# A change to a kernel

A Trainium2 kernel in Tile for eight cores. Each change is traced through the code before it is run; then its result is given, and at the end why.

## The inputs

From the reference program:

~~~python
kernel_name = 'mk_xattn_ffn_d2_seqx_r8_2553f0'
~~~

The reference program's inputs, by name, type and shape, before any split over the cores:

~~~text
x: bfloat16 [16, 64, 256]
ctx_512: bfloat16 [16, 64, 64]
L0_ffn_router_w: bfloat16 [8, 256]
L0_ffn_gate_w: bfloat16 [8, 512, 256]
L0_ffn_up_w: bfloat16 [8, 512, 256]
L0_ffn_down_w: bfloat16 [8, 256, 512]
L1_xattn_Wq: bfloat16 [2048, 256]
L1_xattn_w_kc_q: bfloat16 [16, 128, 192]
L1_xattn_w_kc_kv: bfloat16 [16, 128, 64]
L1_xattn_W_qr: bfloat16 [16, 192, 64]
L1_xattn_W_kr: bfloat16 [16, 64, 64]
L1_xattn_Wo: bfloat16 [256, 2048]
L1_ffn_weight: bfloat16 [256, 256]
L1_ffn_scale: bfloat16 [256]
L1_ffn_expert_masks: bfloat16 [32, 256, 256]
L1_ffn_router_w: bfloat16 [32, 256]
~~~

## The kernel

This version passes the check below. Parts that the changes do not touch are left out, as marked.

~~~python
import numpy as np
from concourse import mybir
F = mybir.dt.float32
B = mybir.dt.bfloat16
H = mybir.dt.float16
ALU = mybir.AluOpType
ACT = mybir.ActivationFunctionType
AX = mybir.AxisListType
EPS = 1e-5
RND = 1536.0
I16 = mybir.dt.int16
C8 = ("core_a", "core_b", "hbm")
GROUPS = [list(range(8))]
def input_shard_spec():
    return {
        "x": (C8, None, None),
        "ctx_512": (C8, None, None),
        "L0_ffn_gate_w": (C8, None, None),
        "L0_ffn_up_w": (C8, None, None),
        "L0_ffn_down_w": (C8, None, None),
        "L1_xattn_Wq": (C8, None),
        "L1_xattn_w_kc_q": (C8, None, None),
        "L1_xattn_w_kc_kv": (C8, None, None),
        "L1_xattn_W_qr": (C8, None, None),
        "L1_xattn_W_kr": (C8, None, None),
        "L1_xattn_Wo": (None, C8),
        "L1_ffn_expert_masks": (C8, None, None),
    }
def _tables():
    ident = np.eye(128, dtype=np.float16)
    sel = np.zeros((128, 2, 2, 2, 64), np.float16)
    for kk in range(4):
        for half in range(2):
            for g in range(4):
                sel[32 * kk + kk * 8 + half * 4 + g, half, g // 2, g % 2, :] = 1
    s32 = np.arange(64, dtype=np.float32)
    def rope(dim):
        inv = (1.0 / 10000.0 ** (np.arange(0, dim, 2, dtype=np.float32) / dim)).astype(np.float32)
        f = s32[:, None] * inv[None, :]
        return np.repeat(np.sin(f), 2, axis=-1), np.repeat(np.cos(f), 2, axis=-1)
    sq, cq = rope(192)
    sk, ck = rope(64)
    c2 = np.zeros((128, 128), np.float16)
    c2[0:64, 0:64] = ck
    c2[64:128, 0:64] = ck
    sk2 = sk.copy()
    sk2[:, :32] *= -1
    c2[0:64, 64:128] = sk2
    c2[64:128, 64:128] = sk2
    rq = np.zeros((96, 2, 2, 2, 2, 64), np.float16)
    rq[:, 0, :, 0] = cq[:, :96].T[:, None, None, :]
# ... lines 52 to 58 stand in the diff
        with tc.sbuf_pool(name="sb", bufs=1) as p, tc.sbuf_pool(name="wk", bufs=3) as wk, \
                tc.psum_pool(name="pa", bufs=4) as pa, tc.psum_pool(name="pb", bufs=3) as pb, \
                tc.psum_pool(name="ph", bufs=1) as ph:
            ET = mybir.EngineType
            with tc.manual_schedule(engines={ET.PE, ET.DVE, ET.Activation, ET.Pool, ET.SP}):
                _emit(tc, ins, outs, p, wk, pa, pb, ph)
def _emit(tc, ins, outs, p, wk, pa, pb, ph):
# ... lines 66 to 75 stand in the diff
        cnt[0] += 1
        return p.tile(shape, dt, name=name, tag=f"{name}_{cnt[0]}")
    def w(shape, dt, name, tag=None):
        return wk.tile(shape, dt, name=name, tag=tag or name)
    def psA(shape, dt, name):
        return pa.tile(shape, dt, name=name, tag="A")
    def psB(shape, dt, name):
        return pb.tile(shape, dt, name=name, tag="B")
    def exchange(dst, stream):
        return tc.collective(replica_groups=GROUPS, shared_outs=[dst], sems=1, stream=stream)
    def send(cc, dst, src, kw=dict(repeat="R p f -> S p R f")):
        cc.remote_dma_broadcast_einops(dst, src, remote_sem=cc.sems[0], **kw)
        cc.wait_inc(cc.sems[0], 16, acquire=[dst])
    D = nc.sync.dma_start
    x = sb([128, 256], B, "x")
    D(out=x[:], in_=ins["x"][:].rearrange("b s d -> (b s) d"))
    ctx = sb([128, 2, 64], B, "ctx")
    cin = ins["ctx_512"][:].rearrange("b s d -> s b d")
    S.dma_start(out=ctx[0:64], in_=cin)
    identt = sb([128, 128], H, "ident")
    D(out=identt[:], in_=id_d[:])
    ident = identt[:]
    S.dma_start(out=ctx[64:128], in_=cin)
    wraw = {}
    for nm in ("gate", "up"):
        t = sb([128, 4, 256], B, nm + "_raw")
        D(out=t[:], in_=ins[f"L0_ffn_{nm}_w"][0].rearrange("(c p) d -> p c d", p=128))
        wraw[nm] = t
    sel = sb([128, 512], H, "sel")
    D(out=sel[:], in_=sel_d[:])
    wqr = sb([96, 2, 2, 64], B, "wqr")
    for half in range(2):
        D(out=wqr[:, half], in_=ins["L1_xattn_W_qr"][:, half * 96:(half + 1) * 96, :].rearrange("h q r -> q h r"))
    t = sb([128, 2, 512], B, "down_raw")
    D(out=t[:], in_=ins["L0_ffn_down_w"][0].rearrange("(c p) d -> p c d", p=128))
    wraw["down"] = t
    wkr = sb([64, 2, 64], B, "wkr")
    D(out=wkr[:], in_=ins["L1_xattn_W_kr"][:].rearrange("h d r -> d h r"))
    wq = sb([128, 2, 256], B, "wq")
    D(out=wq[:], in_=ins["L1_xattn_Wq"][:].rearrange("(h k) d -> k h d", k=128))
    kcq = sb([128, 2, 192], B, "kcq")
    D(out=kcq[:], in_=ins["L1_xattn_w_kc_q"][:].rearrange("h k q -> k h q"))
    kckv = sb([128, 2, 64], B, "kckv")
# ... lines 119 to 124 stand in the diff
    D(out=rw0[:], in_=ins["L0_ffn_router_w"][:])
    fw = sb([128, 2, 256], B, "fw")
    D(out=fw[:], in_=ins["L1_ffn_weight"][:].rearrange("(c p) i -> p c i", p=128))
    fsc = sb([128, 256], B, "fsc")
    D(out=fsc[:], in_=ins["L1_ffn_scale"][:].partition_broadcast(128))
    rw1 = sb([32, 256], B, "rw1")
    D(out=rw1[:], in_=ins["L1_ffn_router_w"][:])
    rot_t = sb([96, 2, 512], H, "rot_t")
    D(out=rot_t[:], in_=rq_d[:].rearrange("q (a n) -> q a n", a=2))
    msk = sb([128, 4, 2, 256], B, "msk")
    D(out=msk[:], in_=ins["L1_ffn_expert_masks"][:].rearrange("e (c p) i -> p e c i", p=128))
    hz = sb([128, 512], B, "hz")
    V.memset(hz[:], 0.0)
    hot = ph.tile([128, 512], F, name="hot", tag="hot")
    def heat(n):
        for _ in range(n):
            T.matmul(hot[:], lhsT=hz[:, 0:128], rhs=hz[:], start=True, stop=True)
    heat(6)
    nhalf = sb([128, 1], F, "nhalf")
    V.memset(nhalf[:], -0.5)
    ones = sb([128, 128], F, "ones")
    V.memset(ones[:], 1.0)
    nm = sb([128, 32], H, "nm")
    V.memset(nm[:], 0.0)
    ctxz = sb([64, 2, 2, 4, 4, 4, 8], H, "ctxz")
    V.memset(ctxz[:], 0.0)
    VB = sb([128, 2, 8, 2, 9], H, "VB")
    G.memset(VB[:], 0.0)
    G.memset(VB[0:64, :, :, 0, 8:9], 1.0)
    G.memset(VB[64:128, :, :, 1, 8:9], 1.0)
    warm = sb([128, 1], F, "warm")
# ... lines 156 to 162 stand in the diff
    cc = cc1.__enter__()
    st = sb([128, 6], F, "l0st")
    mv = sb([128, 2], F, "l0mv")
    V.bn_stats(st[:], x[:])
    V.bn_aggr(mv[:], st[:])
    ve0 = sb([128, 1], F, "ve0")
    V.tensor_scalar(ve0[:], mv[:, 1:2], EPS, None, ALU.add)
    rs0 = sb([128, 1], F, "rs0")
    G.tensor_tensor(rs0[:], ve0[:], nhalf[:], ALU.pow)
    for g in range(4):
        V.tensor_copy(ctxz[:, :, :, g, :, g].rearrange("t b h k d -> t (b h) k d"), ctx[0:64].rearrange("t b (h k d) -> t (b h) k d", h=2, k=4))
    KB = sb([128, 2, 2, 4, 64], H, "KB")
    kbp = [psB([128, 2, 4, 64], H, "kbp") for _ in range(2)]
    for half in range(2):
        for b in range(2):
            for g in range(4):
                T.transpose(kbp[half][:, b, g], ctxz[:, b, half, g].rearrange("t k g d -> t (k g d)"), ident[0:64, 0:64])
    G.tensor_copy(VB[0:64, :, :, 0, 0:8], ctx[0:64].rearrange("t b (k d) -> t b k d", k=8))
    G.tensor_copy(VB[64:128, :, :, 1, 0:8], ctx[64:128].rearrange("t b (k d) -> t b k d", k=8))
    q0 = sb([128, 256], H, "q0")
    V.tensor_scalar(q0[:], x[:], mv[:, 0:1], rs0[:], ALU.subtract, ALU.mult)
    S.copy(KB[:, 0], kbp[0][:])
    qT = sb([128, 2, 128], H, "qT")
    qp = psB([128, 2, 128], H, "qp")
    for half in range(2):
        T.transpose(qp[:, half], q0[:, half * 128:(half + 1) * 128], ident)
    heat(1)
    V.tensor_copy(KB[:, 1], kbp[1][:])
    V.tensor_copy(qT[:], qp[:])
    identb = sb([128, 128], B, "identb")
    G.tensor_copy(identb[:], ident)
    identf = sb([128, 128], F, "identf")
    G.tensor_copy(identf[:], ident)
    nident = sb([128, 128], B, "nident")
    G.tensor_scalar(nident[:], ident, -1.0, 0.0, ALU.mult, ALU.add)
    ck = c2[:, 0:64].unsqueeze(1).to_broadcast([128, 2, 64])
    t1 = sb([128, 2, 64], F, "t1")
    G.tensor_tensor(t1[:], ctx[:], ck, ALU.mult)
    t2 = sb([128, 2, 64], F, "t2")
    G.tensor_tensor(t2[:, :, 0:32], ctx[:, :, 32:64], c2[:, 64:96].unsqueeze(1).to_broadcast([128, 2, 32]), ALU.mult)
    G.tensor_tensor(t2[:, :, 32:64], ctx[:, :, 0:32], c2[:, 96:128].unsqueeze(1).to_broadcast([128, 2, 32]), ALU.mult)
    kvr = sb([128, 2, 64], H, "kvr")
    G.tensor_tensor(kvr[:], t1[:], t2[:], ALU.add)
    cols = sb([128, 3], F, "cols")
    def abs_sum(i, nmw):
        junk = w([128, 1024], B, "junk", "act")
        S.activation(junk[:], wraw[nmw][:].rearrange("p a c -> p (a c)"), ACT.Abs, accum_out=cols[:, i:i + 1])
    abs_sum(0, "gate")
    abs_sum(1, "up")
    Sb = [psA([128, 2, 4, 64], F, "s0") for _ in range(4)]
    for kk in range(4):
        for half in range(2):
            for b in range(2):
                T.matmul(Sb[kk][64 * b:64 * b + 64, half], lhsT=qT[32 * kk:32 * kk + 32, half, 64 * b:64 * b + 64],
                         rhs=KB[32 * kk:32 * kk + 32, half, b].rearrange("p g t -> p (g t)"), start=True, stop=True,
                         tile_position=(32 * kk, 64 * b))
    heat(5)
# ... lines 220 to 223 left out
    def mean_abs(c0, c1_):
        totp = psB([128, 3], F, "totp")
        T.matmul(totp[:, c0:c1_], lhsT=ones[:], rhs=cols[:, c0:c1_], start=True, stop=True)
        return totp
    def thresholds(totp, c0, c1_):
        V.tensor_scalar(bw[:, c0:c1_], totp[:, c0:c1_], 1.0 / 131072.0, EPS, ALU.mult, ALU.max)
        V.tensor_scalar(th[:, c0:c1_], bw[:, c0:c1_], 0.5, None, ALU.mult)
        V.tensor_scalar(nth[:, c0:c1_], bw[:, c0:c1_], -0.5, None, ALU.mult)
    for pr in range(2):
        for kk in (2 * pr, 2 * pr + 1):
            V.tensor_reduce(nm[:, kk * 8:kk * 8 + 8], Sb[kk][:].rearrange("p h g t -> p (h g) t"), axis=AX.X, op=ALU.max, negate=True)
        nm4 = sb([128, 4, 32], H, "nm4")
        V.tensor_copy(nm4[:], nm[:].unsqueeze(1).to_broadcast([128, 4, 32]))
        if pr == 1:
            totp01 = mean_abs(0, 2)
        nmp = psB([128, 128], H, "nmp")
        T.transpose(nmp[:], nm4[:].rearrange("p a c -> p (a c)"), ident)
        nmT = sb([128, 128], H, "nmT")
        V.tensor_copy(nmT[:], nmp[:])
        for kk in (2 * pr, 2 * pr + 1):
            st_ = psA([128, 4, 128], F, "s0")
            for hg in range(4):
                half, gp = hg // 2, hg % 2
                for b in range(2):
                    o_ = st_[:, hg, 64 * b:64 * b + 64]
                    T.matmul(o_, lhsT=KB[32 * kk:32 * kk + 32, half, b, 2 * gp:2 * gp + 2].rearrange("p g t -> p (g t)"),
                             rhs=qT[32 * kk:32 * kk + 32, half, 64 * b:64 * b + 64], start=True, stop=False,
                             tile_position=(32 * kk, 0))
                    T.matmul(o_, lhsT=sel[32 * kk:32 * kk + 32, hg * 128:(hg + 1) * 128],
                             rhs=nmT[32 * kk:32 * kk + 32, 64 * b:64 * b + 64], start=False, stop=True,
                             tile_position=(32 * kk, 0))
            S.activation(E0[:, kk], st_[:], ACT.Exp, scale=float(1.0 / np.sqrt(8.0)))
    tern = {}
    def compare(i, nmw):
        raw = wraw[nmw][:].rearrange("p a c -> p (a c)")
        pos = w([128, 1024], B, "pos", "rl")
        neg = w([128, 1024], B, "neg", "r2")
        V.tensor_scalar(pos[:], raw, th[:, i:i + 1], None, ALU.is_gt)
        V.tensor_scalar(neg[:], raw, nth[:, i:i + 1], None, ALU.is_lt)
        tern[nmw] = (pos, neg)
    wT = {}
    def transpose_weight(nmw):
        wt = sb([128, 1024], B, nmw + "T")
        pos, neg = tern[nmw]
        for j in range(2):
            wp = psB([128, 512], F, "wp")
            for c in range(4):
                if nmw != "down":
                    o = c * 256 + j * 128
                else:
                    o = (c % 2) * 512 + (j * 2 + c // 2) * 128
                T.matmul(wp[:, c * 128:(c + 1) * 128], lhsT=pos[:, o:o + 128], rhs=identb[:], start=True, stop=False)
                T.matmul(wp[:, c * 128:(c + 1) * 128], lhsT=neg[:, o:o + 128], rhs=nident[:], start=False, stop=True)
            S.copy(wt[:, j * 512:(j + 1) * 512], wp[:])
        wT[nmw] = wt
    thresholds(totp01, 0, 2)
    compare(0, "gate")
    compare(1, "up")
    op_ = psB([128, 16, 2, 9], F, "o0")
    for kk in range(4):
        for half in range(2):
            k = half * 4 + kk
            for gp in range(2):
                for b in range(2):
                    T.matmul(op_[64 * b:64 * b + 64, k * 2 + gp].rearrange("p a c -> p (a c)"),
                             lhsT=E0[:, kk, half * 2 + gp, 64 * b:64 * b + 64],
                             rhs=VB[:, b, k].rearrange("p a c -> p (a c)"), start=True, stop=True,
                             tile_position=(0, 64 * b))
    ov = op_[:].rearrange("p a g c -> p (a g) c")
    rc0 = sb([128, 32], F, "rc0")
    V.reciprocal(rc0[:], ov[:, :, 8])
    ao = sb([128, 32, 8], F, "ao")
    V.tensor_tensor(ao[:], ov[:, :, 0:8], rc0[:].unsqueeze(2).to_broadcast([128, 32, 8]), ALU.mult)
    def centre(a, b_, name):
        xs = sb([128, 256], F, name)
        sm_ = sb([128, 1], F, name + "sm")
        V.tensor_tensor_reduce(out=xs[:], in0=a, in1=b_, scale=1.0, scalar=0.0, op0=ALU.add, op1=ALU.add, accum_out=sm_[:])
# ... lines 301 to 314 stand in the diff
    transpose_weight("gate")
    xc = sb([128, 256], F, "xc")
    V.tensor_scalar(xc[:], x1[:], nmean[:], None, ALU.add)
    M1 = sb([128, 1], F, "M1")
    V.tensor_reduce(M1[:], xc[:], axis=AX.X, op=ALU.max, apply_absolute_value=True)
    rs1, rs1_fin = rstd(xc[:], "l1")
    rs1_fin()
    transpose_weight("up")
    abs_sum(2, "down")
    mcl = sb([128, 1], F, "mcl")
    V.tensor_scalar(mcl[:], M1[:], float(EPS * np.sqrt(EPS)), 1.0 / 127.0, ALU.max, ALU.mult)
    rcl = sb([128, 1], F, "rcl")
    V.reciprocal(rcl[:], mcl[:])
    xq = sb([128, 256], H, "xq")
    V.tensor_scalar(xq[:], xc[:], rcl[:], RND, ALU.mult, ALU.add)
    xqp = psB([128, 2, 128], H, "xqp")
    for half in range(2):
        T.transpose(xqp[:, half], xq[:, half * 128:(half + 1) * 128], ident)
    V.tensor_tensor(pay[:, 256:258].bitcast(F), mcl[:], rs1[:], ALU.mult)
    V.tensor_scalar(pay[:, 0:256].bitcast(B), xqp[:].rearrange("p a c -> p (a c)"), RND, 127.0, ALU.subtract, ALU.min)
    send(cc, rcv[:], pay[:])
    cc1.__exit__(None, None, None)
    trp = psB([128, 2, 96], B, "trp")
    for half in range(2):
        T.transpose(trp[:, half], wqr[:, half].rearrange("q h r -> q (h r)"), identb[0:96, 0:96])
    wqrT = sb([128, 192], B, "wqrT")
    V.tensor_copy(wqrT[:], trp[:].rearrange("p a c -> p (a c)"))
    trp2 = psB([128, 64], B, "trp2")
# ... lines 343 to 393 stand in the diff
    cw = sb([128, 8], F, "cw")
    cs = sb([128, 1], F, "cs")
    rcs = sb([128, 1], F, "rcs")
    comb = sb([128, 8], F, "comb")
    diag = sb([128, 8, 128], H, "diag")
    def combine_weights():
        V.max(mx8[:], lg[:])
        V.scalar_tensor_tensor(nv1[:], mx8[:, 0:1], -1.0, rs1[:], ALU.mult, ALU.mult)
        S.activation(e8[:], lg[:], ACT.Exp, bias=nv1[:], scale=rs1[:])
    def combine_diag():
# ... lines 404 to 417 stand in the diff
    yr = sb([128, 8, 256], B, "yr")
    rcf = rcv[:, :, 256:258].bitcast(F).rearrange("p r o -> p (r o)")
    ga = sb([128, 8], F, "ga")
# ... lines 421 to 426 stand in the diff
        gp_ = psA([128, 512], F, "gate")
        up_ = psA([128, 512], F, "up")
        for half in range(2):
            T.matmul(gp_[:], lhsT=rcv[:, r, half * 128:(half + 1) * 128].bitcast(B), rhs=wT["gate"][:, half * 512:(half + 1) * 512], start=half == 0, stop=half == 1)
        for half in range(2):
            T.matmul(up_[:], lhsT=rcv[:, r, half * 128:(half + 1) * 128].bitcast(B), rhs=wT["up"][:, half * 512:(half + 1) * 512], start=half == 0, stop=half == 1)
        rl = w([128, 512], F, "rl")
        S.activation(rl[:], gp_[:], ACT.Relu, scale=ga[:, r:r + 1])
        r2 = w([128, 512], F, "r2")
        S.activation(r2[:], rl[:], ACT.Square)
        ffn[r] = dict(up=up_, r2=r2)
    def ffn_act(r):
        f = ffn[r]
        f["act"] = w([128, 512], F, "act")
        V.scalar_tensor_tensor(f["act"][:], f["up"][:], ua[:, r:r + 1], f["r2"][:], ALU.mult, ALU.mult)
    def ffn_max(r):
        f = ffn[r]
        f["mm"] = w([128, 1], F, "mm")
        V.tensor_reduce(f["mm"][:], f["act"][:], axis=AX.X, op=ALU.max, apply_absolute_value=True)
    def ffn_clamp(r):
        f = ffn[r]
        f["vv"] = w([128, 1], F, "vv")
# ... lines 449 to 455 stand in the diff
        f["ys"] = w([128, 1], F, "ys")
        G.tensor_tensor(f["ys"][:], f["vv"][:], bd127[:], ALU.mult)
    def ffn_tr(r):
        f = ffn[r]
        f["qtp"] = psB([128, 512], H, "qtp")
        for ic in range(4):
            T.transpose(f["qtp"][:, ic * 128:(ic + 1) * 128], f["tm"][:, ic * 128:(ic + 1) * 128], ident)
    def ffn_evac(r):
        f = ffn[r]
        f["qt"] = w([128, 512], B, "qt")
        V.tensor_scalar(f["qt"][:], f["qtp"][:], RND, 127.0, ALU.subtract, ALU.min)
    def ffn_out(r):
        f = ffn[r]
        yp = psB([128, 256], F, "yp")
        for ic in range(4):
            T.matmul(yp[:], lhsT=f["qt"][:, ic * 128:(ic + 1) * 128], rhs=wT["down"][:, ic * 256:(ic + 1) * 256], start=ic == 0, stop=ic == 3)
        S.activation(y[:, r], yp[:], ACT.Copy, scale=f["ys"][:])
    kvT = sb([128, 128], H, "kvT")
    KM = sb([96, 2, 8, 2, 128], H, "KM")
    def key_t():
        kvp = psB([128, 128], F, "kvp")
        for b in range(2):
            for d in range(2):
                T.matmul(kvp[64 * d:64 * d + 64, 64 * b:64 * b + 64], lhsT=kvr[64 * d:64 * d + 64, b], rhs=ident[64 * d:64 * d + 64, 64 * d:64 * d + 64], start=True, stop=True, tile_position=(64 * d, 64 * d))
        S.copy(kvT[:], kvp[:])
    def keys(r, h):
        kmp = psA([96, 2, 2, 128], F, "kmp")
        for rr in range(2):
# ... lines 484 to 530 stand in the diff
        for ic in range(2):
            for oc in range(2):
                o = oc * 256 + ic * 128
# ... lines 534 to 539 stand in the diff
            for oc in range(2):
# ... lines 541 to 569 stand in the diff
                for c in range(2):
# ... lines 571 to 655 stand in the diff
        T.transpose(h3p[:, half], h3[:, half * 128:(half + 1) * 128], ident)
    heat(1)
    h3T = sb([128, 2, 128], H, "h3T")
    V.tensor_copy(h3T[:], h3p[:])
    l3p = psB([128, 32], F, "l3p")
    for half in range(2):
        T.matmul(l3p[:], lhsT=h3T[:, half], rhs=rw1T[:, half], start=half == 0, stop=half == 1)
    heat(2)
    mx3 = sb([128, 1], F, "mx3")
# ... lines 665 to 670 stand in the diff
    yp3 = [psA([128, n], F, "y3") for _, n in OC]
    xms = {}
    def pick(g):
        e, r0 = g // 2, (g % 2) * 4
        ohp = psB([128, 4, 128], F, "ohp")
# ... lines 676 to 684 stand in the diff
        e, r0 = g // 2, (g % 2) * 4
        for j in range(4):
            for half in range(2):
                o = (e % 2) * 512 + half * 256 + OC[oc][0]
                T.matmul(yp3[oc][:], lhsT=xms[g][:, half, j], rhs=Wall[e // 2][:, r0 + j, o:o + OC[oc][1]],
                         start=(g == 0 and j == 0 and half == 0), stop=(g == 7 and j == 3 and half == 1))
    fall = sb([128, 8, 256], B, "fall")
    fin = [sb([128, n], B, f"fin{n}") for _, n in OC]
    pick(0)
    pick(1)
    e3 = sb([128, 32], F, "e3")
    s3 = sb([128, 1], F, "s3")
    S.activation(e3[:], l3p[:], ACT.Exp, bias=nmx3[:], scale=rs3[:], accum_out=s3[:])
    rs3s = sb([128, 1], F, "rs3s")
# ... lines 699 to 704 stand in the diff
        cc = ccf.__enter__()
        for g in range(8):
            if oc == 0 and g + 2 < 8:
                pick(g + 2)
            apply(g, oc)
        V.scalar_tensor_tensor(fin[oc][:], yp3[oc][:], tw[:], x3[:, c0:c0 + n], ALU.mult, ALU.add)
        send(cc, fall[:, :, c0:c0 + n], fin[oc][:])
        ccf.__exit__(None, None, None)
    D(out=out[:].rearrange("(r b) s d -> (b s) r d", r=8), in_=fall[:])
~~~

## The check

Each version is built for the chip and then run in the instruction-level simulator with its race detector on. The run must end, and the outputs must be finite and agree with the reference within bounds. A version can fail by a data race, a semaphore race, a deadlock, NaN or inf, wrong values, a read of memory that it has not written, or a refusal by the build. The simulator fills memory that was never written with NaN and refuses most reads of bytes that still belong to an earlier tile. Tile gives a tile its slot at its first write; tiles of one tag take their slots in the order in which the code first writes them, while other ready work may be reordered; a deadlock over slots is found when the kernel is built. The race detector takes semaphore waits and drains, with what follows from them, as order. Queue order serves between TensorE's matmuls and transposes, except in the row-tile case below; on another engine it does not order a compute instruction's write after an earlier compute instruction's read, whatever the distance. It also counts as data races, when nothing orders them, two engines on one PSUM bank and 32-partition quadrant, reads included; two matmuls from different row tiles of one tiling mode into one bank and quadrant; and two Pool instructions in which different Q7 cores both read or both write the same 16 partitions, the cores being counted from each operand's start partition. A wait on an engine's compute instruction covers its earlier compute instructions. Most reads of SBUF or PSUM bytes last written under another tensor's name are refused, padding included.

## Change 1, to the kernel above

~~~diff
--- before.py
+++ after.py
@@ -52,7 +52,11 @@
     rq[:, 0, :, 1] = cq[:, 96:].T[:, None, None, :]
     rq[:, 1, :, 0] = sq[:, 96:].T[:, None, None, :]
     rq[:, 1, :, 1] = -sq[:, :96].T[:, None, None, :]
-    return ident, sel.reshape(128, 512), c2, rq.reshape(96, 1024)
+    cen = np.full((128, 2, 257), -1.0 / 256.0, np.float16)
+    for c in range(2):
+        cen[np.arange(128), c, c * 128 + np.arange(128)] += 1
+    cen[:, :, 256] = 1.0 / 256.0
+    return ident, sel.reshape(128, 512), c2, rq.reshape(96, 1024), cen.reshape(128, 514)
 def kernel(tc, ins, outs):
     nc = tc.nc
     with nc.allow_low_precision(reason="fp16/bf16 operands"):
@@ -66,10 +70,11 @@
     nc = tc.nc
     V, S, G, T = nc.vector, nc.scalar, nc.gpsimd, nc.tensor
     out = outs[0]
-    id_np, sel_np, c2_np, rq_np = _tables()
+    id_np, sel_np, c2_np, rq_np, cen_np = _tables()
     id_d = nc.inline_tensor(id_np, name="tab_id")
     sel_d = nc.inline_tensor(sel_np, name="tab_sel")
     c2_d = nc.inline_tensor(c2_np, name="tab_k")
+    cen_d = nc.inline_tensor(cen_np, name="tab_cen")
     rq_d = nc.inline_tensor(rq_np, name="tab_q")
     cnt = [0]
     def sb(shape, dt, name):
@@ -119,6 +124,8 @@
     D(out=kckv[:], in_=ins["L1_xattn_w_kc_kv"][:].rearrange("h k d -> k h d"))
     wo = sb([128, 2, 256], B, "wo")
     D(out=wo[:], in_=ins["L1_xattn_Wo"][:].rearrange("(c p) k -> p c k", p=128))
+    cen = sb([128, 2, 257], H, "cen")
+    D(out=cen[:], in_=cen_d[:].rearrange("p (c n) -> p c n", c=2))
     c2 = sb([128, 128], H, "c2")
     D(out=c2[:], in_=c2_d[:])
     rw0 = sb([8, 256], B, "rw0")
@@ -156,7 +163,7 @@
     S.activation(warm[:], nhalf[:], ACT.Exp)
     rcv = sb([128, 8, 258], I16, "rcv")
     pay = sb([128, 258], I16, "pay")
-    NW = 1216
+    NW = 1218
     wsend = sb([128, NW], H, "wsend")
     wall_ = sb([128, 8, NW], H, "wall_")
     cc1 = exchange(rcv[:], "x1")
@@ -301,14 +308,14 @@
         nmn = sb([128, 1], F, name + "nm")
         V.tensor_scalar(nmn[:], sm_[:], -1.0 / 256.0, None, ALU.mult)
         return xs, nmn
-    def rstd(xc_, name):
+    def rstd(xc_, name, up=1.0):
         ssq = sb([128, 1], F, name + "sq")
-        jk = w([128, 256], F, "sqj")
+        jk = w([128, 256], F, "sqj", "qb")
         S.activation(jk[:], xc_, ACT.Square, accum_out=ssq[:])
         ve = sb([128, 1], F, name + "ve")
         rs = sb([128, 1], F, name + "rs")
         def finish():
-            G.tensor_scalar(ve[:], ssq[:], 1.0 / 256.0, EPS, ALU.mult, ALU.add)
+            G.tensor_scalar(ve[:], ssq[:], 1.0 / 256.0, EPS / (up * up), ALU.mult, ALU.add)
             G.tensor_tensor(rs[:], ve[:], nhalf[:], ALU.pow)
         return rs, finish
     x1, nmean = centre(ao[:].rearrange("p h d -> p (h d)"), x[:], "x1")
@@ -343,51 +350,50 @@
     T.transpose(trp2[:], wkr[:].rearrange("d h r -> d (h r)"), identb[0:64, 0:64])
     wkrT = sb([128, 64], B, "wkrT")
     V.tensor_copy(wkrT[:], trp2[:])
+    xcp = psB([128, 2, 128], F, "xcp")
+    for half in range(2):
+        T.transpose(xcp[:, half], xc[:, half * 128:(half + 1) * 128], identf[:])
+    xcT = sb([128, 2, 128], F, "xcT")
+    V.tensor_copy(xcT[:], xcp[:])
+    rwp = psB([128, 2, 8], B, "rwp")
+    for half in range(2):
+        T.transpose(rwp[:, half], rw0[:, half * 128:(half + 1) * 128], identb[0:8, 0:8])
+    rw0T = sb([128, 2, 8], F, "rw0T")
+    V.tensor_copy(rw0T[:], rwp[:])
+    woT = sb([128, 2, 258], H, "woT")
+    for h in range(2):
+        wop = psB([128, 257], F, "wop")
+        for c in range(2):
+            T.matmul(wop[:], lhsT=wo[:, c, h * 128:(h + 1) * 128], rhs=cen[:, c], start=c == 0, stop=c == 1)
+        S.copy(woT[:, h, 0:257], wop[:])
+    lgp = psB([128, 8], F, "lgp")
+    for half in range(2):
+        T.matmul(lgp[:], lhsT=xcT[:, half], rhs=rw0T[:, half], start=half == 0, stop=half == 1)
+    lg = sb([128, 8], F, "lg")
+    V.tensor_copy(lg[:], lgp[:])
     totp2 = mean_abs(2, 3)
     thresholds(totp2, 2, 3)
     bd127 = sb([128, 1], F, "bd127")
     V.tensor_scalar(bd127[:], bw[:, 2:3], 1.0 / 127.0, None, ALU.mult)
     bu127 = sb([128, 1], F, "bu127")
     V.tensor_scalar(bu127[:], bw[:, 1:2], 127.0, None, ALU.mult)
-    xcp = psB([128, 2, 128], F, "xcp")
-    for half in range(2):
-        T.transpose(xcp[:, half], xc[:, half * 128:(half + 1) * 128], identf[:])
-    xcT = sb([128, 2, 128], F, "xcT")
-    V.tensor_copy(xcT[:], xcp[:])
-    rwp = psB([128, 2, 8], B, "rwp")
-    for half in range(2):
-        T.transpose(rwp[:, half], rw0[:, half * 128:(half + 1) * 128], identb[0:8, 0:8])
-    rw0T = sb([128, 2, 8], F, "rw0T")
-    V.tensor_copy(rw0T[:], rwp[:])
-    lgp = psB([128, 8], F, "lgp")
-    for half in range(2):
-        T.matmul(lgp[:], lhsT=xcT[:, half], rhs=rw0T[:, half], start=half == 0, stop=half == 1)
-    lg = sb([128, 8], F, "lg")
-    V.tensor_copy(lg[:], lgp[:])
-    wop = psB([128, 2, 2, 128], B, "wop")
-    for h in range(2):
-        for c in range(2):
-            T.transpose(wop[:, h, c], wo[:, c, h * 128:(h + 1) * 128], identb[:])
-    woT = sb([128, 2, 256], B, "woT")
-    V.tensor_copy(woT[:], wop[:].rearrange("p h c o -> p h (c o)"))
-    compare(2, "down")
     def Aall(c, r, lo, n):
         return wall_[:, r, c * 384 + lo:c * 384 + lo + n]
     def prep_a(c):
         ap_ = psB([128, 384], F, "ap")
         for h in range(2):
             T.matmul(ap_[:, h * 192:(h + 1) * 192], lhsT=wq[:, h, c * 128:(c + 1) * 128], rhs=kcq[:, h], start=True, stop=True)
-        V.tensor_copy(wsend[:, c * 384:(c + 1) * 384], ap_[:])
+        S.copy(wsend[:, c * 384:(c + 1) * 384], ap_[:])
     def prep_m():
         mp = psB([128, 192], F, "mp")
         for h in range(2):
             T.matmul(mp[64 * h:64 * h + 64], lhsT=wkrT[64 * h:64 * h + 64], rhs=wqrT[64 * h:64 * h + 64], start=True, stop=True, tile_position=(64 * h, 64 * h))
         V.tensor_copy(wsend[:, 768:960], mp[:])
     def prep_v():
-        vp = psB([128, 256], F, "vp")
+        vp = psB([128, 257], F, "vp")
         for h in range(2):
-            T.matmul(vp[64 * h:64 * h + 64], lhsT=kckv[:, h], rhs=woT[:, h], start=True, stop=True, tile_position=(0, 64 * h))
-        V.tensor_copy(wsend[:, 960:1216], vp[:])
+            T.matmul(vp[64 * h:64 * h + 64], lhsT=kckv[:, h], rhs=woT[:, h, 0:257], start=True, stop=True, tile_position=(0, 64 * h))
+        V.tensor_copy(wsend[:, 960:1217], vp[:])
     mx8 = sb([128, 8], F, "mx8")
     nv1 = sb([128, 1], F, "nv1")
     e8 = sb([128, 8], F, "e8")
@@ -404,14 +410,11 @@
         V.scalar_tensor_tensor(cw[:], lg[:], mx8[:, 1:2], e8[:], ALU.is_ge, ALU.mult, accum_out=cs[:])
         V.reciprocal(rcs[:], cs[:])
         V.tensor_scalar(comb[:], cw[:], rcs[:], None, ALU.mult)
-        V.tensor_tensor(diag[:], ident.unsqueeze(1).to_broadcast([128, 8, 128]), comb[:].unsqueeze(2).to_broadcast([128, 8, 128]), ALU.mult)
-    wpos = sb([128, 512], B, "wpos")
-    wneg = sb([128, 512], B, "wneg")
-    fwf = fw[:].rearrange("p c i -> p (c i)")
-    V.tensor_scalar(wpos[:], fwf, 0.25, None, ALU.is_gt)
-    V.tensor_scalar(wneg[:], fwf, -0.25, None, ALU.is_lt)
+        G.tensor_tensor(diag[:], ident.unsqueeze(1).to_broadcast([128, 8, 128]), comb[:].unsqueeze(2).to_broadcast([128, 8, 128]), ALU.mult)
     combine_weights()
-    heat(2)
+    prep_a(0)
+    prep_a(1)
+    prep_m()
     ccw = exchange(wall_[:], "wa")
     cc = ccw.__enter__()
     y = sb([128, 8, 256], B, "y")
@@ -421,6 +424,7 @@
     V.tensor_scalar(ga[:], rcf, bw[:, 0:1], None, ALU.mult)
     ua = sb([128, 8], F, "ua")
     V.tensor_scalar(ua[:], rcf, bu127[:], None, ALU.mult)
+    V.memset(wsend[:, 1217:1218], 0.0)
     ffn = {}
     SK = 3
     def ffn_in(r):
@@ -449,7 +453,7 @@
         V.tensor_scalar(f["vv"][:], f["mm"][:], 1.0 / 127.0, EPS, ALU.mult, ALU.max)
     def ffn_round(r):
         f = ffn[r]
-        rv = w([128, 1], F, "rv")
+        f["rv"] = rv = w([128, 1], F, "rv")
         V.reciprocal(rv[:], f["vv"][:])
         f["tm"] = w([128, 512], H, "tm")
         (V if r == 7 else G).tensor_scalar(f["tm"][:], f["act"][:], rv[:], RND, ALU.mult, ALU.add)
@@ -484,47 +488,11 @@
             for half in range(2):
                 T.matmul(kmp[:, rr, half], lhsT=wall_[64 * h:64 * h + 64, r + rr, 768 + half * 96:768 + (half + 1) * 96], rhs=kvT[64 * h:64 * h + 64], start=True, stop=True, tile_position=(64 * h, 0))
         S.copy(KM[:, h, r:r + 2], kmp[:])
-    cc2 = None
-    for i in range(8 + SK):
-        t_ = i - SK
-        if t_ >= 0:
-            ffn_tr(t_)
-        if i < 8:
-            ffn_in(i)
-        if 1 <= i <= 8:
-            ffn_max(i - 1)
-        if t_ >= 0:
-            ffn_evac(t_)
-        if 1 <= i <= 8:
-            ffn_clamp(i - 1)
-            ffn_round(i - 1)
-        if i < 8:
-            ffn_act(i)
-        if t_ >= 0:
-            ffn_out(t_)
-        if i == 0:
-            prep_a(0)
-            prep_a(1)
-        if i == 1:
-            prep_m()
-            prep_v()
-            send(cc, wall_[:], wsend[:])
-            ccw.__exit__(None, None, None)
-            cc2 = exchange(yr[:], "x2")
-            cc = cc2.__enter__()
-            transpose_weight("down")
-        if i == 2:
-            key_t()
-            combine_diag()
-        if i == 8:
-            keys(0, 0)
-            keys(0, 1)
-        if i == 9:
-            keys(2, 0)
-    send(cc, yr[:], y[:], dict(rearrange="R p S f -> S p R f"))
-    cc2.__exit__(None, None, None)
-    Wall = [sb([128, 8, 1024], B, f"Wall{e}") for e in range(2)]
-    wms = [sb([128, 1024], B, f"wm{e}") for e in range(2)]
+    wpos = sb([128, 512], B, "wpos")
+    wneg = sb([128, 512], B, "wneg")
+    fwf = fw[:].rearrange("p c i -> p (c i)")
+    V.tensor_scalar(wpos[:], fwf, 0.25, None, ALU.is_gt)
+    V.tensor_scalar(wneg[:], fwf, -0.25, None, ALU.is_lt)
     wts = sb([128, 2, 256], B, "wts")
     def masked_base():
         wtp = psB([128, 2, 256], F, "wtp")
@@ -534,6 +502,55 @@
                 T.matmul(wtp[:, ic, oc * 128:(oc + 1) * 128], lhsT=wpos[:, o:o + 128], rhs=identb[:], start=True, stop=False)
                 T.matmul(wtp[:, ic, oc * 128:(oc + 1) * 128], lhsT=wneg[:, o:o + 128], rhs=nident[:], start=False, stop=True)
         V.tensor_tensor(wts[:], wtp[:], fsc[:].unsqueeze(1).to_broadcast([128, 2, 256]), ALU.mult)
+    for i in range(8):
+        t_ = i - SK
+        if t_ >= 0:
+            ffn_tr(t_)
+        ffn_in(i)
+        if i == 0:
+            compare(2, "down")
+            combine_diag()
+            prep_v()
+            send(cc, wall_[:], wsend[:])
+            ccw.__exit__(None, None, None)
+            cc2 = exchange(yr[:], "x2")
+            cc = cc2.__enter__()
+        if i >= 1:
+            ffn_max(i - 1)
+        if t_ >= 0:
+            ffn_evac(t_)
+        if i >= 1:
+            ffn_clamp(i - 1)
+        if i == 7:
+            ffn_round(i - 1)
+        else:
+            ffn_act(i)
+            if i >= 1:
+                ffn_round(i - 1)
+        if i == 1:
+            transpose_weight("down")
+            key_t()
+        if t_ >= 0:
+            ffn_out(t_)
+    ffn_tr(5)
+    ffn_evac(5)
+    ffn_act(7)
+    ffn_tr(6)
+    ffn_max(7)
+    ffn_clamp(7)
+    ffn_round(7)
+    ffn_out(5)
+    ffn_evac(6)
+    ffn_out(6)
+    keys(0, 0)
+    ffn_tr(7)
+    ffn_evac(7)
+    keys(0, 1)
+    ffn_out(7)
+    send(cc, yr[:], y[:], dict(rearrange="R p S f -> S p R f"))
+    cc2.__exit__(None, None, None)
+    Wall = [sb([128, 8, 1024], B, f"Wall{e}") for e in range(2)]
+    wms = [sb([128, 1024], B, f"wm{e}") for e in range(2)]
     def masked(e):
         mp_ = psB([128, 2, 256], B, "mkp")
         for ic in range(2):
@@ -541,29 +558,32 @@
                 T.transpose(mp_[:, ic, oc * 128:(oc + 1) * 128], msk[:, e, oc, ic * 128:(ic + 1) * 128], identb[:])
         V.tensor_tensor(wms[e // 2][:, (e % 2) * 512:(e % 2 + 1) * 512], mp_[:].rearrange("p a c -> p (a c)"), wts[:].rearrange("p a c -> p (a c)"), ALU.mult)
     masked_base()
+    keys(2, 0)
     keys(2, 1)
     masked(0)
+    keys(4, 0)
     masked(1)
-    keys(4, 0)
-    masked(2)
-    masked(3)
     keys(4, 1)
-    keys(6, 0)
+    heat(1)
     x2p = psB([128, 256], F, "x2p")
     for e in range(8):
         T.matmul(x2p[:], lhsT=diag[:, e], rhs=yr[:, e], start=e == 0, stop=e == 7)
     x2, nmean2 = centre(x2p[:], x1[:], "x2")
+    UP = 64.0
     h2t = sb([128, 256], H, "h2t")
-    V.tensor_scalar(h2t[:], x2[:], nmean2[:], None, ALU.add)
-    rs2, rs2_fin = rstd(h2t[:], "l2")
+    V.tensor_scalar(h2t[:], x2[:], nmean2[:], 1.0 / UP, ALU.add, ALU.mult)
+    rs2, rs2_fin = rstd(h2t[:], "l2", UP)
     rs2_fin()
+    xc2 = sb([128, 256], F, "xc2")
+    G.tensor_scalar(xc2[:], x2[:], nmean2[:], 1.0 / UP, ALU.add, ALU.mult)
     hp = psB([128, 2, 128], H, "hp")
     for half in range(2):
         T.transpose(hp[:, half], h2t[:, half * 128:(half + 1) * 128], ident)
     hT = sb([128, 2, 128], H, "hT")
     V.tensor_copy(hT[:], hp[:])
     at = {}
-    def queries(r):
+    GR = [(0, 1), (2, 3), (4, 5), (6,), (7,)]
+    def queries(r, pool_sin):
         qbp = psA([96, 2, 2, 128], F, "qbp")
         for h in range(2):
             for half in range(2):
@@ -571,85 +591,108 @@
                     T.matmul(qbp[:, h, half], lhsT=Aall(c, r, h * 192 + half * 96, 96), rhs=hT[:, c], start=c == 0, stop=c == 1)
         qb = w([96, 512], H, "qb")
         S.copy(qb[:], qbp[:].rearrange("p h a t -> p (h a t)"))
-        qc = w([96, 2, 2, 128], H, "qc")
-        qs = w([96, 2, 2, 128], H, "qs")
+        qc = p.tile([96, 2, 2, 128], H, name="qc", tag=f"qc{r % 4}")
+        qs = p.tile([96, 2, 2, 128], H, name="qs", tag=f"qs{r % 4}")
         V.tensor_tensor(qc[:].rearrange("p h a t -> p (h a t)"), qb[:], rot_t[:, 0], ALU.mult)
-        V.tensor_tensor(qs[:].rearrange("p h a t -> p (h a t)"), qb[:], rot_t[:, 1], ALU.mult)
-        at[r] = dict(qc=qc, qs=qs)
-    def scores(r):
-        f = at[r]
-        qc, qs = f["qc"], f["qs"]
-        f["sc"] = sc = psA([128, 2, 64], F, "sc")
-        for h in range(2):
+        (G if pool_sin else V).tensor_tensor(qs[:].rearrange("p h a t -> p (h a t)"), qb[:], rot_t[:, 1], ALU.mult)
+        at[r] = (qc, qs)
+    def scores(g):
+        n = len(GR[g])
+        sc = psA([128, n, 2, 64], F, "sc")
+        at["sc", g] = sc
+        for j, r in enumerate(GR[g]):
+            qc, qs = at[r]
+            for h in range(2):
+                for b in range(2):
+                    terms = [(qc, 0, 0), (qc, 1, 1), (qs, 1, 0), (qs, 0, 1)]
+                    for i, (qq, a, kh) in enumerate(terms):
+                        T.matmul(sc[64 * b:64 * b + 64, j, h], lhsT=qq[:, h, a, 64 * b:64 * b + 64], rhs=KM[:, h, r, kh, 64 * b:64 * b + 64],
+                                 start=j == 0 and h == 0 and i == 0, stop=i == 3, tile_position=(0, 64 * b), skip_group_check=True)
+    def row_max(g):
+        nx = w([128, 2 * len(GR[g])], F, "nx")
+        at["nx", g] = nx
+        V.tensor_reduce(nx[:], at["sc", g][:].rearrange("p j h l -> p (j h) l"), axis=AX.X, op=ALU.max, negate=True)
+    def expo(g):
+        n = 2 * len(GR[g])
+        sc = at["sc", g][:].rearrange("p j h l -> p (j h) l")
+        T.matmul(sc, lhsT=identf[:], rhs=at["nx", g][:].unsqueeze(2).to_broadcast([128, n, 64]), start=False, stop=True, skip_group_check=True)
+        E = w([128, n, 64], H, "E")
+        at["E", g] = E
+        S.activation(E[:], sc, ACT.Exp, scale=rs2[:])
+    def row_sum(g):
+        at["sm", g] = sm = w([128, 2 * len(GR[g])], F, "sm")
+        V.tensor_reduce(sm[:], at["E", g][:], axis=AX.X, op=ALU.add)
+    def normal(g):
+        n = 2 * len(GR[g])
+        rsm = w([128, n], F, "rsm")
+        V.reciprocal(rsm[:], at["sm", g][:])
+        En = w([128, n, 64], H, "En")
+        (V if g >= 3 else G).tensor_tensor(En[:], at["E", g][:], rsm[:].unsqueeze(2).to_broadcast([128, n, 64]), ALU.mult)
+        at["En", g] = En
+    def flip(g):
+        n = len(GR[g])
+        ep = psB([128, n, 128], H, "ep")
+        for j in range(n):
+            T.transpose(ep[:, j], at["En", g][:, 2 * j:2 * j + 2].rearrange("p h l -> p (h l)"), ident)
+        at["ET", g] = ET_ = w([128, n, 128], H, "ET")
+        S.copy(ET_[:], ep[:])
+    def context(g):
+        n = len(GR[g])
+        cp = psB([128, n, 2, 64], F, "cp")
+        for j in range(n):
             for b in range(2):
-                terms = [(qc, 0, 0), (qc, 1, 1), (qs, 1, 0), (qs, 0, 1)]
-                for i, (qq, a, kh) in enumerate(terms):
-                    T.matmul(sc[64 * b:64 * b + 64, h], lhsT=qq[:, h, a, 64 * b:64 * b + 64], rhs=KM[:, h, r, kh, 64 * b:64 * b + 64], start=i == 0, stop=i == 3, tile_position=(0, 64 * b))
-        nx = w([128, 2], F, "nx")
-        V.tensor_reduce(nx[:], sc[:], axis=AX.X, op=ALU.max, negate=True)
-        f["nb"] = w([128, 2], F, "nb")
-        V.tensor_scalar(f["nb"][:], nx[:], rs2[:], None, ALU.mult)
-    def expo(r):
-        f = at[r]
-        f["E"] = w([128, 2, 64], H, "E")
-        for h in range(2):
-            S.activation(f["E"][:, h], f["sc"][:, h], ACT.Exp, bias=f["nb"][:, h:h + 1], scale=rs2[:])
-        sm = w([128, 2], F, "sm")
-        V.tensor_reduce(sm[:], f["E"][:], axis=AX.X, op=ALU.add)
-        rsm = w([128, 2], F, "rsm")
-        V.reciprocal(rsm[:], sm[:])
-        f["En"] = w([128, 2, 64], H, "En")
-        (V if r == 7 else G).tensor_tensor(f["En"][:], f["E"][:], rsm[:].unsqueeze(2).to_broadcast([128, 2, 64]), ALU.mult)
-    def flip(r):
-        f = at[r]
-        ep = psB([128, 128], H, "ep")
-        T.transpose(ep[:], f["En"][:].rearrange("p h l -> p (h l)"), ident)
-        f["ET"] = w([128, 128], H, "ET")
-        S.copy(f["ET"][:], ep[:])
-    def context(r):
-        f = at[r]
-        cp = psB([128, 2, 64], F, "cp")
-        for b in range(2):
-            for h in range(2):
-                T.matmul(cp[64 * h:64 * h + 64, b], lhsT=kvr[64 * h:64 * h + 64, b], rhs=f["ET"][64 * h:64 * h + 64, 64 * b:64 * b + 64], start=True, stop=True, tile_position=(64 * h, 64 * h))
-        f["cT"] = w([128, 128], H, "cT")
-        S.copy(f["cT"][:], cp[:].rearrange("p b s -> p (b s)"))
-    aop = psB([128, 256], F, "aop")
-    def project(r):
-        T.matmul(aop[:], lhsT=at[r]["cT"][:], rhs=wall_[:, r, 960:1216], start=r == 0, stop=r == 7)
+                for h in range(2):
+                    T.matmul(cp[64 * h:64 * h + 64, j, b], lhsT=kvr[64 * h:64 * h + 64, b], rhs=at["ET", g][64 * h:64 * h + 64, j, 64 * b:64 * b + 64], start=True, stop=True, tile_position=(64 * h, 64 * h))
+        at["cT", g] = cT = w([128, n, 128], H, "cT")
+        S.copy(cT[:], cp[:].rearrange("p j b s -> p j (b s)"))
+    aop = psB([128, 257], F, "aop")
+    def project(g):
+        for j, r in enumerate(GR[g]):
+            T.matmul(aop[:], lhsT=at["cT", g][:, j], rhs=wall_[:, r, 960:1217], start=r == 0, stop=r == 7)
     ccm = None
-    for i in range(14):
-        if i < 8:
-            queries(i)
-        if 0 <= i - 1 < 8:
+    NG = len(GR)
+    for i in range(NG + 6):
+        g = i
+        if 0 <= i - 3 < NG:
+            row_sum(i - 3)
+        if g < NG:
+            queries(GR[g][0], False)
+        if 0 <= i - 2 < NG:
+            expo(i - 2)
+        if 0 <= i - 3 < NG:
+            normal(i - 3)
+        if g < NG and len(GR[g]) > 1:
+            queries(GR[g][1], True)
+        if 0 <= i - 1 < NG:
             scores(i - 1)
-        if 0 <= i - 2 < 8:
-            expo(i - 2)
-        if 0 <= i - 4 < 8:
+            row_max(i - 1)
+        if 0 <= i - 4 < NG:
             flip(i - 4)
-        if 0 <= i - 5 < 8:
+        if 0 <= i - 5 < NG:
             context(i - 5)
-        if 0 <= i - 6 < 8:
+        if 0 <= i - 6 < NG:
             project(i - 6)
         if i == 0:
+            keys(6, 0)
             keys(6, 1)
-        if i in (0, 4):
-            ccm = exchange(Wall[i // 4][:], f"wf{i}")
+            masked(2)
+            masked(3)
+        if i in (0, 2):
+            ccm = exchange(Wall[i // 2][:], f"wf{i}")
             cc = ccm.__enter__()
-        if i in (1, 5):
-            send(cc, Wall[i // 4][:], wms[i // 4][:])
+        if i in (1, 3):
+            send(cc, Wall[i // 2][:], wms[i // 2][:])
             ccm.__exit__(None, None, None)
-        if i == 8:
+        if i == 5:
             r1p = psB([128, 2, 32], B, "r1p")
             for half in range(2):
                 T.transpose(r1p[:, half], rw1[:, half * 128:(half + 1) * 128], identb[0:32, 0:32])
             rw1T = sb([128, 2, 32], B, "rw1T")
             S.copy(rw1T[:], r1p[:])
-    heat(3)
-    x3, nmean3 = centre(aop[:], x2[:], "x3")
+    heat(2)
     h3 = sb([128, 256], H, "h3")
-    V.tensor_scalar(h3[:], x3[:], nmean3[:], None, ALU.add)
-    rs3, rs3_fin = rstd(h3[:], "l3")
+    V.scalar_tensor_tensor(h3[:], aop[:, 0:256], 1.0 / UP, xc2[:], ALU.mult, ALU.add)
+    rs3, rs3_fin = rstd(h3[:], "l3", UP)
     rs3_fin()
     h3p = psB([128, 2, 128], H, "h3p")
     for half in range(2):
@@ -665,6 +708,8 @@
     V.tensor_reduce(mx3[:], l3p[:], axis=AX.X, op=ALU.max)
     oh = sb([128, 32], H, "oh")
     V.tensor_scalar(oh[:], l3p[:], mx3[:], None, ALU.is_ge)
+    amean = sb([128, 1], F, "amean")
+    V.tensor_copy(amean[:], aop[:, 256:257])
     nmx3 = sb([128, 1], F, "nmx3")
     V.scalar_tensor_tensor(nmx3[:], mx3[:], -1.0, rs3[:], ALU.mult, ALU.mult)
     OC = [(0, 192), (192, 64)]
@@ -676,9 +721,9 @@
         for j in range(4):
             eg = (r0 + j) * 4 + e
             T.matmul(ohp[:, j], lhsT=oh[:, eg:eg + 1].to_broadcast([128, 128]), rhs=ident, start=True, stop=True)
-        ohb = w([128, 4, 128], H, "ohb")
+        ohb = w([128, 4, 128], H, "ohb", "tm")
         S.copy(ohb[:], ohp[:])
-        xm = sb([128, 2, 4, 128], H, "xm")
+        xm = w([128, 2, 4, 128], H, "xm", ("rl", "r2", "act")[g % 3])
         V.tensor_tensor(xm[:], h3T[:].unsqueeze(2).to_broadcast([128, 2, 4, 128]), ohb[:].unsqueeze(1).to_broadcast([128, 2, 4, 128]), ALU.mult)
         xms[g] = xm
     def apply(g, oc):
@@ -699,6 +744,8 @@
     V.reciprocal(rs3s[:], s3[:])
     tw = sb([128, 1], F, "tw")
     V.tensor_tensor(tw[:], rs3s[:], rs3[:], ALU.mult)
+    x3 = sb([128, 256], F, "x3")
+    V.scalar_tensor_tensor(x3[:], aop[:, 0:256], amean[:], x2[:], ALU.add, ALU.add)
     for oc in range(2):
         c0, n = OC[oc]
         ccf = exchange(fall[:, :, c0:c0 + n], f"f{oc}")
~~~

### Trace

1. Hunks in order.
 - `_tables` returns a fifth table `cen`; `cen_d` and an SBUF tile `cen` [128,2,257] H are loaded.
 - `NW` goes 1216 to 1218, for `wsend`, `wall_`.
 - `rstd` gains `up`; `sqj` moves to tag "qb".
 - Router logits move earlier; `woT` becomes a centred product; `compare(2)` moves into the loop.
 - `prep_a` evacuates on S; `prep_v` has 257 columns; `diag` moves to G.
 - The FFN loop is cut to 8 trips with a hand-written tail.
 - `h2t` is scaled by 1/64; `xc2` is new.
 - Attention runs in groups `GR`; `sc` is shared per group; the max is subtracted by a matmul.
 - `aop` has 257 columns; `x3` is computed late; `ohb` and `xm` take tags "tm", "rl", "r2", "act".

2. Is the centred Wo the same mathematics? `wop = sum_c wo[:,c,h].T @ cen[:,c]`, with `cen` = identity minus 1/256 and column 256 equal to 1/256. So `woT[k,n]` = Wo[n,k] minus the mean over n, and column 256 is that mean. Both 1-1/256 and 1/256 are exact in fp16. The sum over r in `project` is linear, so `aop[:,0:256]` is the centred attention output and `aop[:,256]` its mean. `h3 = aop/64 + xc2` equals the centred x3 over 64, and `x3 = aop + amean + x2` restores it. The algebra agrees.

3. Does the scale of 64 cancel? `ssq` is 1/4096 of the true one and EPS is divided by 4096, so `rs` is 64 times larger. Scores use `scale=rs2`, the final `tw` uses `rs3`, and `nmx3` uses `rs3`; each multiplies something linear in h/64. The routing compare is scale-free.

4. Is every column of `wsend` written before the send? `prep_a`: 0:384, 384:768; `prep_m`: 768:960; `prep_v`: 960:1217; `V.memset(wsend[:, 1217:1218], 0.0)` covers the last. All precede `send` at i == 0. Column 257 of `woT` is never written, but `woT[:, h, 0:257]` never reads it. `vp`, `wop` and `aop` take 1028 bytes, under one 2 KiB bank. Mixed B and H operands also occur in `diag` against `yr`.

5. Written bits in `scores`: `start=j == 0 and h == 0 and i == 0`. For b=0 this clears the bank on partitions 0-63, for b=1 on 64-127. The Trainium skill states that `first_mm` clears bits for the bank in the quadrants written and later matmuls overwrite where the bit is clear. So j=0,h=1,i=0 overwrites columns 64:128, and i=1..3 add. j=1 likewise in columns 128:256. No later start falls in that bank before `expo`. There a full 128-partition matmul with start=False adds identity times the negated maximum; every addressed bit is set, so it adds. The result is score minus max, and Exp with `rs2` is right. Group size 2 gives 256 fp32 columns, 1 KiB.

6. Could the `expo` matmul collide with `row_max` reading the same bank? The matmul reads `nx`, which `row_max` writes, so it follows by data dependence, and Exp follows the matmul by a tile dependence. Both matmul kinds begin at row 0, so no pair of different row tiles arises.

7. PSUM "A", 4 slots, manual order. i=0: q0, q1, two `kmp`. i=1: q2, q3, sc0. i=2: q4, expo(0) on sc0, q5, sc1. Live at most: sc0, q4, q5, sc1 = 4, and the q slots free through the S copies. S order at i=2 is qb4, E0, qb5; E0 needs nx0 from V at i=1. No cycle. i=4: q7, expo(2), sc3. Last trip i=10 only projects group 4.

8. PSUM "B", 3 slots. `aop` is first written at i=6 after `ep` and `cp`, and stays until `x3`. Two slots remain for `ep` and `cp`, freed by S copies. After the loop: `aop`, `h3p`, `l3p`. `h3p` frees with `h3T`, so pick(0) takes that slot; pick(1) needs `S.copy(ohb)` of pick(0), which stands before `e3` on S. V does `oh`, `amean`, `nmx3`, both `xm`, then `x3`. Nothing waits on a later item.

9. Single-slot tags `qc{r%4}`, `qs{r%4}`: r=4 is written at i=2 and the earlier user r=0 is read by scores(0) at i=1. r=6 at i=3 against r=2, read by scores(1) at i=2. r=7 at i=4 against r=3, also scores(1). All readers come earlier in program order, so the reuse waits are satisfiable.

10. FFN loop and tail. `ys`, 3 slots: at i=7 `ffn_round(6)` gives live 4, 5, 6; `ffn_out(4)` ends that trip; `ffn_round(7)` then takes the slot of 4. `tm` is released by `ffn_tr`. Tag "rl": gate pos, up pos, rl(0), then down pos reuses the gate slot, whose transpose is past. Tag "r2": neg(down), r2(0), r2(1) at i=1; at i=2 `ffn_act(0)` has freed one. `act(7)` follows `ffn_round(6)`. In the tail qtp5, qtp6, yp5 fill exactly three "B" slots, and `ffn_evac(5)` frees one. `ffn_out` covers 0..4 in the loop and 5, 6, 7 after; `wT["down"]` appears at i=1, before `ffn_out(0)` at i=3.

11. Keys: (0,0), (0,1) in the tail, (2,*) and (4,*) before the loop, (6,*) at i=0; all eight precede their scores, and `kvT` is written at i=1. `masked(2)`, `masked(3)` at i=0 precede the send at i=3; `Wall` indices i//2 give 0 and 1.

12. `xm` is 2048 bytes, matching [128,512] F in tags "rl", "r2", "act"; 8 tiles over nine slots: 3, 3, 2. All survive to the oc == 1 pass. `sqj` and `qb` are each 1024 bytes, and `sqj` is never read. SBUF: eight 2 KiB `xm` tiles leave pool p, while `cen`, `xc2` and two more rotary tiles add about 4 KiB, so space shrinks.

13. New Pool work: `diag`, `xc2`, `qs` read SBUF only and start at partition 0, so core k keeps its own 16 partitions throughout. `aop` reads go to V, with one PSUM input each.

14. Weighing: no fault was met. The riskiest new access is the start=False accumulation into `sc`, closed by the single start per b and by `expo` reading `nx`. The left-out lines and the builder's acceptance of `skip_group_check` remain unseen. The forecast is a pass.

Verdict before the run: it passes the check (chance of passing: 83 in 100).

### Result

The version passed the check.

## Why change 1 passed

A near version produced NaN or inf:

~~~text
concourse.bass_interp.WorkerFailure: Worker process crashed during simulation: 2 (exit code 1), 7 (exit code 1)
Worker 2 raised bass_rust.NonfiniteError: rsm_1203 has 24576 nonfinite elements, 75%
(The other workers' errors are in this exception's `raised`, and on stderr.)
~~~

From that version to this one:

~~~diff
--- before.py
+++ after.py
@@ -607,7 +607,8 @@
                     terms = [(qc, 0, 0), (qc, 1, 1), (qs, 1, 0), (qs, 0, 1)]
                     for i, (qq, a, kh) in enumerate(terms):
-                        T.matmul(sc[64 * b:64 * b + 64, j, h], lhsT=qq[:, h, a, 64 * b:64 * b + 64], rhs=KM[:, h, r, kh, 64 * b:64 * b + 64], start=i == 0, stop=i == 3, tile_position=(0, 64 * b))
+                        T.matmul(sc[64 * b:64 * b + 64, j, h], lhsT=qq[:, h, a, 64 * b:64 * b + 64], rhs=KM[:, h, r, kh, 64 * b:64 * b + 64],
+                                 start=j == 0 and h == 0 and i == 0, stop=i == 3, tile_position=(0, 64 * b), skip_group_check=True)
     def row_max(g):
-        nx = w([128, 2 * len(GR[g])], B, "nx")
+        nx = w([128, 2 * len(GR[g])], F, "nx")
         at["nx", g] = nx
         V.tensor_reduce(nx[:], at["sc", g][:].rearrange("p j h l -> p (j h) l"), axis=AX.X, op=ALU.max, negate=True)
@@ -615,5 +616,5 @@
         n = 2 * len(GR[g])
         sc = at["sc", g][:].rearrange("p j h l -> p (j h) l")
-        T.matmul(sc, lhsT=identb[:], rhs=at["nx", g][:].unsqueeze(2).to_broadcast([128, n, 64]), start=False, stop=True, skip_group_check=True)
+        T.matmul(sc, lhsT=identf[:], rhs=at["nx", g][:].unsqueeze(2).to_broadcast([128, n, 64]), start=False, stop=True, skip_group_check=True)
         E = w([128, n, 64], H, "E")
         at["E", g] = E
~~~

The score bank could most easily have broken. Up to four blocks (j, h) of 64 columns share it, and `expo` later adds the negated maximum with `start=False`. The line that keeps it right is `start=j == 0 and h == 0 and i == 0`. By the Trainium skill's PSUM page, `first_mm` clears the written-bits of the whole bank over the quadrants written, and a matmul without it adds only where the bit is set. One start per 64-partition half therefore leaves every bit set.

The near version had `start=i == 0`, so each block's start cleared the bits of the earlier ones. In a two-member group only the fourth block keeps its bits, and the `expo` matmul overwrites the other three with the bare negated maximum. The message fits: `rsm_1203` read as a [128, 4, 64] broadcast has 32768 elements, and 24576 is three quarters of them, three blocks of four. Likely the exponentials underflowed in fp16, the sums became 0 and the reciprocals inf.

The same step also added `skip_group_check=True` to the score matmuls and moved `nx` and the identity from bf16 to fp32. No run separates these edits, but rounding of the maximum would not pick out exactly three blocks. On a chip the same bit rule would overwrite those blocks (not run).

The trace in hindsight. The forecast was right. Step 5 decided it: it followed the bits block by block and found the single start per half that the near version lacked. Step 6 closes the bank order by the read of `nx`. Step 12's space sum is incomplete: `E`, `En`, `ET` and `cT` each grow from 256 to 512 bytes in three slots, 3072 bytes in all. `ohb` and `sqj` losing their own tags gives back 3072 bytes each, so its finding stands. Step 4 answered the mixed bf16 and fp16 operands only by pointing to `diag` against `yr`. The result settles that doubt, as well as step 14's about `skip_group_check` and the left-out lines.

To carry over. When a change makes a later `start=False` matmul add onto several blocks of one PSUM bank, count the starts in that bank and quadrant: a start for a later block clears the earlier blocks' bits, and the add becomes an overwrite.
